# A change to a kernel

A Trainium2 kernel in raw Bass. Each change is traced through the code before it is run; then its result is given, and at the end why.

## The inputs

From the reference program:

~~~python
kernel_name = 'mk_gnn_ffn_d1_gnn_r8_b538a9'
_drawn_inputs = setup_inputs
def setup_inputs(seed: int=0):
    np.random.seed(seed)
    _w = jnp.asarray
    def _rec_inputs():
        import jax
        import jax.numpy as jnp
        _gk = jax.random.key(seed)
        x = -6.415e-05 + 1 * jax.random.normal(jax.random.fold_in(_gk, 1), (2500, 512), jnp.float32)
        src = jax.random.randint(jax.random.fold_in(_gk, 2), (80000,), 0, 2500, jnp.int32)
        dst = jax.random.randint(jax.random.fold_in(_gk, 3), (80000,), 0, 2500, jnp.int32)
        _o = jnp.argsort(dst, stable=True)
        src = src[_o]
        dst = dst[_o]
        return (x, src, dst)
    x, src, dst = _rec_inputs()
    def _L0_gnn_setup():
        import jax, jax.numpy as jnp
        import numpy as np
        N_NODES = 2500
        key = jax.random.key(seed)
        ks = jax.random.split(key, 6)
        d = 512
        E = 80000
        x = jax.random.normal(ks[0], (N_NODES, d), dtype=jnp.float32)
        edge_index = jax.random.randint(ks[1], (2, E), 0, N_NODES, dtype=jnp.int64)
        s = 1.0 / np.sqrt(d)
        W1 = jax.random.uniform(ks[2], (d, d), jnp.float32, -s, s)
        b1 = jax.random.uniform(ks[3], (d,), jnp.float32, -s, s)
        W2 = jax.random.uniform(ks[4], (d, d), jnp.float32, -s, s)
        b2 = jax.random.uniform(ks[5], (d,), jnp.float32, -s, s)
        return {'x': x, 'edge_index': edge_index, 'W1': W1, 'b1': b1, 'W2': W2, 'b2': b2}
    _L0_gnn_all = _L0_gnn_setup()
    _L0_gnn_in = {k: v for k, v in _L0_gnn_all.items() if k in ('W1', 'b1', 'W2', 'b2')}
    del _L0_gnn_all
    def _L0_ffn_setup():
        import jax, jax.numpy as jnp
        import numpy as np
        B, L, D, H, E, K = (8, 1024, 512, 256, 8, 2)
        SCALE = 0.02
        key = jax.random.key(seed)
        ks = jax.random.split(key, 6)
        return {'x': jax.random.normal(ks[0], (B, L, D), dtype=jnp.float32), 'Wg': jax.random.normal(ks[1], (D, E), dtype=jnp.float32) * SCALE, 'W1': jax.random.normal(ks[2], (E, D, H), dtype=jnp.float32) * SCALE, 'b1': jax.random.normal(ks[3], (E, H), dtype=jnp.float32) * SCALE, 'W2': jax.random.normal(ks[4], (E, H, D), dtype=jnp.float32) * SCALE, 'b2': jax.random.normal(ks[5], (E, D), dtype=jnp.float32) * SCALE}
    _L0_ffn_all = _L0_ffn_setup()
    _L0_ffn_in = {k: v for k, v in _L0_ffn_all.items() if k in ('Wg', 'W1', 'b1', 'W2', 'b2')}
    del _L0_ffn_all
    return {'x': x, 'src': src, 'dst': dst, 'L0_gnn_W1': _L0_gnn_in['W1'], 'L0_gnn_b1': _L0_gnn_in['b1'], 'L0_gnn_W2': _L0_gnn_in['W2'], 'L0_gnn_b2': _L0_gnn_in['b2'], 'L0_ffn_Wg': _L0_ffn_in['Wg'], 'L0_ffn_W1': _L0_ffn_in['W1'], 'L0_ffn_b1': _L0_ffn_in['b1'], 'L0_ffn_W2': _L0_ffn_in['W2'], 'L0_ffn_b2': _L0_ffn_in['b2']}
def setup_inputs(seed=0):
    import zlib
    import numpy as np
    out = dict(_drawn_inputs(seed))
    spreads = {}
    factors = {'L0_gnn_b1': 8.0, 'L0_gnn_b2': 3.601, 'L0_ffn_b1': 36.336, 'L0_ffn_b2': 6.562}
    for name, (base, spread) in spreads.items():
        noise = np.random.default_rng([zlib.crc32(name.encode()), seed]).standard_normal(out[name].shape)
        drawn = base * np.exp(spread * noise) if base else spread * noise
        out[name] = jnp.asarray(drawn.astype(out[name].dtype))
    for name, factor in factors.items():
        out[name] = (out[name] * factor).astype(out[name].dtype)
    return out
~~~

## The kernel

This version passes the check below. Parts that the changes do not touch are left out, as marked.

~~~python
from contextlib import ExitStack
import concourse.bass as bass
from concourse import mybir
F32 = mybir.dt.float32
F32R = mybir.dt.float32r
F16 = mybir.dt.float16
BF16 = mybir.dt.bfloat16
I32 = mybir.dt.int32
U32 = mybir.dt.uint32
ALU = mybir.AluOpType
ACT = mybir.ActivationFunctionType
AX = mybir.AxisListType
N, D, E = 2500, 512, 80000
P = 125
T = N // P
KC = D // 128
# ... lines 17 to 19 left out
W = 20
NW = N // W
MW = W * T
HW = W // 2
MH = MW // 2
KS = 4
# ... lines 26 to 28 left out
G = 5
GN = N // G
# ... lines 31 to 35 left out
RING = 4
NE, H, HC = 8, 256, 2
B = 256
# ... lines 39 to 41 left out
NT = 2 * (NB + 1)
# ... lines 43 to 49 left out
def gnn_moe(nc, x, src, dst, gW1, gb1, gW2, gb2, Wg, eW1, eb1, eW2, eb2, out):
    ctx = ExitStack()
    with ctx:
        def sem(name):
            return ctx.enter_context(nc.semaphore(name))
        def allocator(stack):
            return lambda name, shape, dt: stack.enter_context(nc.sbuf_tensor(name, shape, dt))
        edge_rows = nc.dram_tensor("edge_rows", [ROWS, 2 * CH], F32).ap()
        spans_d = nc.dram_tensor("spans_d", [2, NCH], F32).ap()
        xt_d = nc.dram_tensor("xt_d", [N, D], F32).ap()
# ... lines 60 to 63 left out
        ident = keep("ident", [128, 128], F32)
# ... lines 65 to 68 left out
        Wg_sb = keep("Wg_sb", [128, KC, NE], F32)
        logits = keep("logits", [P, T, NE], F32)
# ... lines 71 to 73 left out
        sb = allocator(graph)
# ... lines 75 to 84 left out
        general.close()
        counts = sb("counts", [128, 2, T, GN], BF16)
        gather = ExitStack()
# ... lines 88 to 93 stand in the diff
        b1_col = sb("b1_col", [128, KC], F32)
        b2_row = sb("b2_row", [P, D], F32)
        key_w = sb("key_w", [128, NW, SL, 2], F16)
# ... lines 97 to 103 left out
        sb = allocator(early)
# ... lines 105 to 131 left out
        sb = allocator(late)
        hT_hi = sb("hT_hi", [128, KC, GN], F32R)
        hT_lo = sb("hT_lo", [128, KC, GN], F32R)
# ... lines 135 to 142 stand in the diff
        graph.close()
        ffn = ExitStack()
        sb = allocator(ffn)
# ... lines 146 to 179 left out
        sb = allocator(route)
        before = sb("before", [P, P], F16)
# ... lines 182 to 204 left out
        sb = allocator(work)
# ... lines 206 to 217 left out
        psum = ctx.enter_context(nc.psum_tensor("psum", [128, 8, 512], F32))
        WIN, AGG, SM = 0, 2, 6
        names = (
            "dst_in src_in next_blank next_in x_in_a x_in_b x_in_c x_in_d w1_in w2_in small_in tables spans_ready keys_ready "
            "spans_out spans_in rows_out idx_ready gathered rows_turned rows_used stats_ready std_ready xn_ready xn_hi_ready "
# ... lines 223 to 229 stand in the diff
            "ew_in_a ew_in_b w_hi_ready w_lo_ready eb_in b2_in_a b2_in_b xg_in_a xg_in_b xg_in_c x_now_ready turned xT_hi_ready xT_ready up_done "
            "gelu_ready he_ready down_done y0_taken y1_taken y_scaled waits_known rows_free y_out_a y_out_b").split()
        S = {n: sem(n) for n in names}
# ... lines 233 to 240 stand in the diff
        b2_in = [S["b2_in_a"], S["b2_in_b"]]
        def stepper(eng, s):
            count = [0]
            def step(ins):
                ins.then_inc(s, 1)
                count[0] += 1
                eng.wait_ge(s, count[0])
# ... lines 248 to 253 left out
        def _(sp):
            for cut in CUTS:
                sp.dma_start(dst_i[cut], dst.rearrange("(p e) -> p e", p=P)[cut]).then_inc(S["dst_in"], 16)
            for cut in CUTS:
                sp.dma_start(src_i[cut], src.rearrange("(p e) -> p e", p=P)[cut]).then_inc(S["src_in"], 16)
# ... lines 259 to 265 left out
            for t in range(T):
                if t == 4:
# ... lines 268 to 272 left out
                    for cut in CUTS:
                        sp.dma_start(edge_rows[0:NCH, :].rearrange("(p c) e -> p (c e)", p=P)[cut],
                                     edge_rows_sb[cut].rearrange("p c a e -> p (c a e)")).then_inc(S["rows_out"], 16)
                    sp.wait_ge(S["spans_out"], 16)
                    sp.dma_start(spans_b[:], spans_d.rearrange("(o a) c -> o a c", o=1).broadcast_to([NW, 2, NCH])).then_inc(S["spans_in"], 16)
                if t >= 4:
                    sp.wait_ge(S["xn_ready"], t - 3)
                for cut in CUTS:
                    sp.dma_start(x_in[cut, t % 4], x_tiles[cut, t]).then_inc(x_in_sems[t % 4], 16)
            sp.wait_ge(S["range_ready"], 2)
            sp.dma_start(range_d[:, 2 * NW:], flag_i[:]).then_inc(S["range_out"], 16)
            sp.wait_ge(S["range_out"], 16)
            sp.dma_start(range_row[:, 2 * NW:], range_d[:, 2 * NW:]).then_inc(S["range_in"], 16)
            sp.wait_ge(S["range_in"], 16)
            flag = sp.value_load(range_row[0:1, 2 * NW:], min_val=0, max_val=1)
            with sp.If(flag > 0):
                sp.wait_ge(S["bounds_ready"], 1)
                sp.dma_start(range_d[0, 0:2 * NW].rearrange("(w a) -> w a", a=2), span_i[:]).then_inc(S["bounds_out"], 16)
                sp.wait_ge(S["bounds_out"], 16)
                sp.dma_start(range_row[:, 0:2 * NW], range_d[:, 0:2 * NW]).then_inc(S["bounds_in"], 16)
# ... lines 293 to 300 left out
            def store(g, tiles):
                for q in tiles:
                    n = 4 * g + q
# ... lines 304 to 311 stand in the diff
                if e >= 2:
                    sp.wait_ge(S["w_hi_ready"], e - 1)
                    sp.wait_ge(S["w_lo_ready"], e - 1)
                sp.dma_start(w_raw[:, e % 2, 0].rearrange("p (k h) -> p k h", k=KC),
                             eW1[e].rearrange("(k p) h -> p k h", p=128)).then_inc(ew_in[e % 2], 16)
# ... lines 317 to 334 stand in the diff
                if it < G:
                    sp.wait_ge(S["counts_ready"], WG * (it + 1))
                    with sp.If(flag > 0):
# ... lines 338 to 345 stand in the diff
            sp.dma_start(eb1_col[:], eb1.rearrange("e (k p) -> p (e k)", p=128), allow_slow_non_contiguous=True).then_inc(S["eb_in"], 16)
            load_expert(3)
            load_expert(4)
            def load_bias(k):
# ... lines 350 to 353 left out
                sp.dma_start(b2_now[:, k % 2], eb2[bass.ds(expert, 1), :].broadcast_to([128, D])).then_inc(b2_in[k % 2], 16)
# ... lines 355 to 379 left out
        def _(pool):
# ... lines 381 to 402 left out
            cols = self_cols[:].rearrange("p (w h) -> p w h", w=W)
# ... lines 404 to 408 left out
            pool.iota(win_base[:], pattern=[[MH, 2], [MW, NW]], base=0, channel_multiplier=0, **small).then_inc(S["tables"], 1)
# ... lines 410 to 425 left out
            def split_low(e):
                pool.wait_ge(ew_in[e % 2], 32 * (e // 2 + 1))
                pool.wait_ge(S["w_hi_ready"], e + 1)
                pool.tensor_tensor(w1_lo[e][:], w_raw[:, e % 2, 0].rearrange("p (k h) -> p k h", k=KC), w1_hi[e][:].bitcast(F32), ALU.subtract)
                pool.tensor_tensor(w2_lo[e][:], w_raw[:, e % 2, 1].rearrange("p (k h) -> p k h", k=HC), w2_hi[e][:].bitcast(F32), ALU.subtract)\
                    .then_inc(S["w_lo_ready"], 1)
            pool.wait_ge(S["small_in"], 48)
            for g in range(G):
                for m in range(KC):
                    pool.wait_ge(S["relu_ready"], 4 * g + m + 1)
                    if m == 0 and g >= 1:
                        pool.wait_ge(S["mlp2_done"], 4 * g)
# ... lines 438 to 451 stand in the diff
            pool.iota(iota_p[:], pattern=[[0, 1]], base=1, channel_multiplier=1, **small)
            pool.iota(lane[:].rearrange("p (k i) -> p k i", i=4), pattern=[[0, NT // 4], [128, 4]], base=N + 1, channel_multiplier=1, **small)
            pool.iota(landed_before[:].rearrange("p (k two) -> p k two", two=2), pattern=[[32, (NB + 1) // 2], [0, 2]], base=0,
# ... lines 455 to 461 left out
            pool.affine_select(out=goes_on[:], in_=goes_on[:], compare_op=ALU.is_gt, fill=0.0, base=0,
                               pattern=[[0, NE], [1, T]], channel_multiplier=0).then_inc(S["route_tables"], 1)
# ... lines 464 to 469 left out
            def add_rows(k):
                pool.wait_ge(S["rows_free"], k + 1)
                for i in range(2):
                    pool.wait_ge(S["y_scaled"], 2 * k + i + 1)
# ... lines 474 to 479 stand in the diff
            for k in range(NB):
                if k == 0:
# ... lines 482 to 486 left out
        def _(act):
            step = stepper(act, S["act_step"])
            for n, (raw, s) in enumerate(((gW1, S["w1_in"]), (gW2, S["w2_in"]))):
# ... lines 490 to 492 left out
                if n == 0:
                    act.dma_start(Wg_sb[:], Wg.rearrange("(k p) e -> p k e", p=128)).then_inc(S["small_in"], 16)
                    act.dma_start(b1_col[:], gb1.rearrange("(k p) -> p k", p=128), allow_slow_non_contiguous=True).then_inc(S["small_in"], 16)
                    act.dma_start(b2_row[:], gb2.rearrange("(o n) -> o n", o=1).broadcast_to([P, D])).then_inc(S["small_in"], 16)
                    act.wait_ge(S["tables"], 2)
                    for t in range(T):
                        act.wait_ge(S["stats_ready"], t + 1)
                        act.activation(std1[:, t:t + 1], mv1[:, t, 1:2], ACT.Sqrt, bias=eps_t[0:P, 0:1]).then_inc(S["std_ready"], 1)
                        if t >= 1:
                            act.wait_ge(S["xn_ready"], t)
                            act.activation(xn_hi[:, t - 1], xn[:, (t - 1) % 2], ACT.Copy).then_inc(S["xn_hi_ready"], 1)
                    act.wait_ge(S["xn_ready"], T)
# ... lines 505 to 553 stand in the diff
                            w = WG * it + WP * part + j
                            act.wait_ge(S["win_done"], w + 1)
                            if part == 0 and j == 0 and it >= 2:
                                act.wait_ge(S["agg_done"], it - 1)
                            place = W * (WP * part + j)
                            act.activation(counts[:, it % 2, :, place:place + W],
                                           psum[:, WIN + j % 2, 0:MW].rearrange("p (w h) -> p h w", w=W),
                                           ACT.Copy).then_inc(S["counts_ready"], 1)
                        if 0 <= it - 3 and (part, j) == (2, 2):
# ... lines 563 to 589 stand in the diff
                for i in range(2):
                    act.wait_ge(S["turned"], 2 * k + i + 1)
                    act.activation(xT_hi[:, :, i * 128:(i + 1) * 128], psum[:, i].rearrange("p (c n) -> p c n", c=KC), ACT.Copy)\
                       .then_inc(S["xT_hi_ready"], 1)
            def take_block(k):
                act.wait_ge(xg_in[k % XB], 32 * (k // XB + 1))
                if k >= 1:
                    act.wait_ge(S["turned"], 2 * k)
                act.activation(x_now[:], xg[:, k % XB], ACT.Copy).then_inc(S["x_now_ready"], 1)
# ... lines 599 to 622 left out
        def _(dve):
# ... lines 624 to 639 left out
            def normalise_end(t):
# ... lines 641 to 644 left out
                ins = dve.tensor_scalar(xn[:, t % 2], x_in[:, t % 4], mv1[:, t, 0:1], rstd1[:, t:t + 1],
                                        ALU.subtract, ALU.mult)
                ins.then_inc(S["xn_ready"], 1)
            def find_windows():
# ... lines 649 to 653 left out
                for a in range(2):
                    ins = dve.tensor_scalar(slot_i[:, a], slot_iota[:], first[:, a:a + 1], None, ALU.add)
# ... lines 656 to 689 left out
            with dve.If(flag > 0):
# ... lines 691 to 728 left out
                dve.wait_ge(S["gen_stored"], NW + 1)
            def one_hots(w):
                if w >= RING:
                    dve.wait_ge(S["win_done"], w - RING + 1)
                for hot, iota, value, width in ((hot_key, iota_key, key_w, MH), (hot_lo, iota_lo, lo_w, 128)):
                    shape = [128, SL, width // 2, 2]
                    ins = dve.tensor_tensor(hot[:, w % RING].rearrange("p s (n two) -> p s n two", two=2),
# ... lines 736 to 738 left out
                ins.then_inc(S["hot_ready"], 1)
            def split_sums(g):
                if g == 0:
                    dve.wait_ge(S["w_split"], 2)
                for c in range(KC):
                    dve.wait_ge(S["hT_hi_ready"], 4 * g + c + 1)
                    dve.tensor_tensor(hT_lo[:, c], psum[:, AGG + c, 0:GN], hT_hi[:, c].bitcast(F32), ALU.subtract)\
# ... lines 746 to 757 stand in the diff
                dve.wait_ge(S["std2_ready"], n + 1)
# ... lines 759 to 771 stand in the diff
                    dve.max(top[:, n], logits[:, n]).then_inc(S["top_ready"], 1)
                for q in tiles:
# ... lines 774 to 780 stand in the diff
                        if it < G:
                            one_hots(WG * it + WP * part + j)
                        if 0 <= it - 3 and (part, j) == (3, 3):
                            gate_take(it - 3, (0, 1))
                        if 0 <= it - 3 and (part, j) == (4, 2):
# ... lines 786 to 806 stand in the diff
            for c in range(2):
                ins = dve.tensor_tensor(chosen[:, c], experts, topf[:, c].rearrange("p (n o) -> p n o", o=1).broadcast_to([P, T, NE]),
                                        ALU.is_equal)
            step(ins)
            dve.tensor_tensor(either[:], chosen[:, 0], chosen[:, 1], ALU.add).then_inc(S["chosen_ready"], 1)
# ... lines 812 to 829 left out
            for c in range(2):
                ins = dve.tensor_tensor(picked[:, c], chosen[:, c], slot_of[:].rearrange("p e n -> p n e"), ALU.mult)
# ... lines 832 to 841 left out
            def pair_over(ap, rows, width):
                return ap.rearrange("p n (o two) -> p n o two", o=1).broadcast_to([P, rows, width // 2, 2])
            dve.tensor_copy(dest_tile16[:], twice(dest_tile[:]))
            step(dve.scalar_tensor_tensor(dest_row[:], twice(dest_tile[:]), -128.0, twice(dest[:]), ALU.mult, ALU.add))
# ... lines 846 to 851 stand in the diff
            for n in range(0, 2 * T, SPREAD):
                dve.tensor_tensor(pairs(at_row[:, n:n + SPREAD]), row_pairs(iota_128[:], SPREAD),
# ... lines 854 to 884 left out
            def turned_low(k):
                for i in range(2):
                    dve.wait_ge(S["xT_hi_ready"], 2 * k + i + 1)
                    part = slice(i * 128, (i + 1) * 128)
# ... lines 889 to 923 left out
        def _(pe):
            mm = pe.matmul
# ... lines 926 to 936 left out
            with pe.If(flag > 0):
                pe.wait_ge(S["rows_used"], SL)
                for n, (v, j) in enumerate((v, j) for v in range(2) for j in range(CPP)):
                    ins = pe.transpose(psum[:, AGG + n // 4, 128 * (n % 4):128 * (n % 4) + P], edge_rows_sb[:, j, v], ident[0:P, 0:P])
# ... lines 941 to 944 left out
                bank = psum[:, WIN, 0:MW]
                pe.wait_ge(S["bounds_in"], 16)
                with pe.Fori(0, NW) as w:
# ... lines 948 to 951 left out
                    with pe.Fori(start, end) as c:
                        n = pe.snap(visit, min_val=0, max_val=NW * NCH)
                        pe.wait_ge(S["gen_ready"], n + 1)
                        mm(bank, gen_lo[:], gen_key[:], start=False, stop=False).then_inc(S["gen_free"], 1)
# ... lines 956 to 958 left out
            def window(w, j):
                free = {0: w, 1: w - 1}.get(j, w - 1)
                if free > 0:
                    pe.wait_ge(S["counts_ready"], free)
# ... lines 963 to 969 left out
            def sums(g, part):
# ... lines 971 to 974 left out
                for t in range(TP * part, TP * part + TP):
# ... lines 976 to 978 left out
                    for n, half in enumerate((xn_hi, xn_lo)):
                        for c in range(KC):
                            ins = mm(psum[:, AGG + c, 0:GN], half[:, t, c * 128:(c + 1) * 128], counts[0:P, g % 2, t],
                                     start=(t == 0 and n == 0), stop=(t == T - 1 and n == 1))
                if part == PARTS - 1:
                    ins.then_inc(S["agg_main"], 1)
                    with pe.If(flag > 0):
                        pe.wait_ge(S["rest_in"], 16 * (g + 1))
                        for t in range(T):
                            for half in (xn_hi, xn_lo):
                                for c in range(KC):
                                    mm(psum[:, AGG + c, 0:GN], half[:, t, c * 128:(c + 1) * 128], counts[0:P, g % 2, t],
                                       start=False, stop=(t == T - 1 and half is xn_lo), skip_group_check=True)
# ... lines 992 to 1001 stand in the diff
                cols = slice(m * 128, (m + 1) * 128)
# ... lines 1003 to 1024 stand in the diff
                for q in tiles:
                    n = 4 * g + q
# ... lines 1027 to 1036 stand in the diff
            def gate(g, tiles):
                for q in tiles:
                    n = 4 * g + q
                    pe.wait_ge(S["xt_T_ready"], n + 1)
                    for c in range(KC):
# ... lines 1042 to 1049 stand in the diff
                            window(WG * it + WP * part + j, j)
                        if 0 <= it - 3:
                            if (part, j) == (2, 2):
                                gate_turn(it - 3, (0, 1))
                            if (part, j) == (3, 0):
# ... lines 1055 to 1069 stand in the diff
            mm(psum[0:P, 0, 0:T * NE], before[:], choices, start=True, stop=True)
            mm(psum[0:P, 1, 0:T * NE], ones16[:], choices, start=True, stop=True).then_inc(S["ranked"], 1)
            pe.wait_ge(S["parts_ready"], 2)
            for n in range(2 * T):
                if n % SPREAD == 0:
                    pe.wait_ge(S["spread_ready"], n // SPREAD + 1)
                ins = mm(psum[:, 2, 0:2 * NT], at_row[:, n], token_part[:, n].rearrange("p a s -> p (a s)"),
                         start=(n == 0), stop=(n == 2 * T - 1))
            ins.then_inc(S["spread_done"], 1)
            def turn(k):
                pe.wait_ge(S["x_now_ready"], k + 1)
                for i in range(2):
                    for c in range(KC):
                        ins = pe.transpose(psum[:, i, c * 128:(c + 1) * 128], x_now[:, i, c * 128:(c + 1) * 128], ident[:])
                    ins.then_inc(S["turned"], 1)
            pe.wait_ge(S["score_parts"], 2)
            for n in range(2 * T):
                ins = mm(psum[:, 6, 0:2 * NT], at_row[:, n], token_part[:, n].rearrange("p a s -> p (a s)"),
                         start=(n == 0), stop=(n == 2 * T - 1))
            ins.then_inc(S["score_spread"], 1)
# ... lines 1090 to 1093 left out
            for e in range(NE):
                end = pe.value_load(end_i[0:1, e:e + 1], min_val=1, max_val=NB)
                pe.wait_ge(S["w_lo_ready"], e + 1)
                with pe.Fori(start, end) as k:
                    pe.wait_ge(S["xT_ready"], k * 2 + 2)
                    trio = [(w1_hi, xT_hi), (w1_lo, xT_hi), (w1_hi, xT_lo)]
                    for m in range(HC):
                        cols = slice(m * 128, (m + 1) * 128)
                        for c in range(KC):
                            for i, (w_, x_) in enumerate(trio):
                                ins = mm(psum[:, 2 + m, 0:B], w_[e][:, c, cols], x_[:, c], start=(c == 0 and i == 0),
# ... lines 1105 to 1108 left out
                    for m in range(HC):
                        pe.wait_ge(S["he_ready"], k * 2 + (m + 1))
                        for i in range(2):
                            if m == 0:
                                pe.wait_ge((S["y0_taken"], S["y1_taken"])[i], k + 1)
                            for n, (h_, w_) in enumerate(trio):
                                ins = mm(psum[:, 4 + i, :], h_[:, m, i * 128:(i + 1) * 128], w_[e][:, m],
# ... lines 1116 to 1124 left out
                    pe.sem_inc(S["turned"], 2)
# ... lines 1126 to 1145 left out
~~~

## The check

Each version is built for the chip and then run in the instruction-level simulator with its race detector on. The run must end, and the outputs must be finite and agree with the reference within bounds. A version can fail by a data race, a semaphore race, a deadlock, NaN or inf, wrong values, a read of memory that it has not written, or a refusal by the build. The simulator fills memory that was never written with NaN and refuses most reads of bytes that still belong to an earlier tile. The race detector takes semaphore waits and drains, with what follows from them, as order. Queue order serves between TensorE's matmuls and transposes, except in the row-tile case below; on another engine it does not order a compute instruction's write after an earlier compute instruction's read, whatever the distance. It also counts as data races, when nothing orders them, two engines on one PSUM bank and 32-partition quadrant, reads included; two matmuls from different row tiles of one tiling mode into one bank and quadrant; and two Pool instructions in which different Q7 cores both read or both write the same 16 partitions, the cores being counted from each operand's start partition. A wait on an engine's compute instruction covers its earlier compute instructions. Most reads of SBUF or PSUM bytes last written under another tensor's name are refused, padding included.

## Change 1, to the kernel above

~~~diff
--- before.py
+++ after.py
@@ -88,6 +88,9 @@
         slot_rows = allocator(gather)("slot_rows", [NW, SL, 2 * CH], F32)
         dst_next = allocator(gather)("dst_next", [P, 2, CPP * CH], I32)
         gather.close()
+        turned = ExitStack()
+        gate_x = allocator(turned)("gate_x", [128, 4, KC * P], F32)
+        turned.close()
         hot_key = sb("hot_key", [128, RING, SL, MH], F16)
         hot_lo = sb("hot_lo", [128, RING, SL, 128], F16)
         W1_hi, W1_lo, W2_hi, W2_lo = (sb(n, [128, KC, D], F32R) for n in ("W1_hi", "W1_lo", "W2_hi", "W2_lo"))
@@ -135,8 +138,8 @@
         h1 = sb("h1", [128, 2, GN], F32)
         h1_hi = sb("h1_hi", [128, KC, GN], F32R)
         h1_lo = sb("h1_lo", [128, KC, GN], F32R)
-        x_res = sb("x_res", [P, 2, D], F32)
-        x2 = sb("x2", [P, 2, D], F32)
+        x_res = sb("x_res", [P, 4, D], F32)
+        x2 = sb("x2", [P, 4, D], F32)
         xt = sb("xt", [P, 4, D], F32)
         ln2 = sb("ln2", [P, 2, 10], F32)
         late.close()
@@ -223,7 +226,7 @@
             "xn_lo_ready w_split flaws_ready flaws_done range_ready range_out range_in bounds_step bounds_ready bounds_out bounds_in "
             "gen_cleared gen_turned gen_taken gen_free gen_ready gen_win gen_half gen_split gen_stored gen_saved counts_in rest_in "
             "hot_ready win_done counts_ready counts_final agg_main agg_done hT_hi_ready hT_ready mlp1_done relu_ready h1_split "
-            "mlp2_done x2_ready std2_ready xt_ready res_in_a res_in_b res_sum x2_out_a x2_out_b xt_turned xt_T_ready gate_done "
+            "mlp2_done x2_ready std2_ready xt_ready res_in_a res_in_b res_in_c res_in_d res_sum x2_out_a x2_out_b x2_out_c x2_out_d xt_turned xt_T_ready gate_done "
             "gate_taken top_ready topi_ready dve_step act_step pool_step "
             "spare_out x2_landed route_tables chosen_ready ranked slots_known at_tile_ready parts_ready spread_ready spread_done tokens_ready "
             "shifted_ready exp_ready score_parts score_spread targets_ready "
@@ -233,8 +236,8 @@
         block = ctx.enter_context(nc.Block())
         x_tiles = x.rearrange("(p t) d -> p t d", t=T)
         x_in_sems = [S["x_in_a"], S["x_in_b"], S["x_in_c"], S["x_in_d"]]
-        res_in = [S["res_in_a"], S["res_in_b"]]
-        x2_out = [S["x2_out_a"], S["x2_out_b"]]
+        res_in = [S["res_in_" + c] for c in "abcd"]
+        x2_out = [S["x2_out_" + c] for c in "abcd"]
         ew_in = [S["ew_in_a"], S["ew_in_b"]]
         xg_in = [S["xg_in_" + c] for c in "abc"]
         y_out = [S["y_out_a"], S["y_out_b"]]
@@ -304,8 +307,8 @@
                     rows = slice(n * P, (n + 1) * P)
                     sp.wait_ge(S["xt_ready"], n + 1)
                     for cut in CUTS:
-                        sp.dma_start(out[rows, :][cut], x2[cut, q % 2]).then_inc(x2_out[q % 2], 16)
-                        sp.dma_start(xt_d[rows, :][cut], xt[cut, q]).then_inc(x2_out[q % 2], 16)
+                        sp.dma_start(out[rows, :][cut], x2[cut, q]).then_inc(x2_out[q], 16)
+                        sp.dma_start(xt_d[rows, :][cut], xt[cut, q]).then_inc(x2_out[q], 16)
             def group_counts(n, g):
                 return counts[:, g % 2], counts_d[n, :, :, g * GN:(g + 1) * GN]
             def load_expert(e):
@@ -317,18 +320,12 @@
                 sp.dma_start(w_raw[:, e % 2, 1].rearrange("p (k h) -> p k h", k=HC),
                              eW2[e].rearrange("(k p) h -> p k h", p=128)).then_inc(ew_in[e % 2], 16)
             sp.dma_start(out[N:N + PAD, :], x[0:PAD, :]).then_inc(S["spare_out"], 16)
-            for it in range(G + 3):
+            for it in range(G + 1):
                 if 0 <= it - 3:
                     store(it - 3, (2, 3))
-                if it == G + 1:
-                    sp.wait_ge(S["agg_done"], G)
-                    load_expert(0)
-                    load_expert(1)
-                if 0 <= it - 2 < G:
+                if 0 <= it - 2:
                     store(it - 2, (0, 1))
-                if it == G + 1:
-                    load_expert(2)
-                if 0 <= it - 1 < G:
+                if 0 <= it - 1:
                     with sp.If(flag > 0):
                         sp.wait_ge(S["agg_main"], it)
                         sp.dma_start(*group_counts(1, it - 1)).then_inc(S["rest_in"], 16)
@@ -338,8 +335,14 @@
                         sp.dma_start(*group_counts(0, it)).then_inc(S["counts_in"], 16)
                         sp.wait_ge(S["counts_in"], 16 * (it + 1))
                     sp.sem_inc(S["counts_final"], 1)
-            for b in range(2):
-                sp.wait_ge(x2_out[b], 64 * 2 * G)
+            sp.wait_ge(S["agg_done"], G)
+            load_expert(0)
+            load_expert(1)
+            store(G - 2, (2, 3))
+            store(G - 1, range(4))
+            load_expert(2)
+            for q in range(4):
+                sp.wait_ge(x2_out[q], 64 * G)
             sp.wait_ge(S["spare_out"], 16)
             sp.sem_inc(S["x2_landed"], 1)
             sp.wait_ge(S["gate_done"], T)
@@ -438,14 +441,11 @@
                     pool.tensor_tensor(h1_lo[:, m], h1[:, m % 2], h1_hi[:, m].bitcast(F32), ALU.subtract)\
                         .then_inc(S["h1_split"], 1)
                 for q in range(4):
-                    pool.wait_ge(res_in[q % 2], 32 * (2 * g + q // 2 + 1))
-                    pool.tensor_tensor(x_res[:, q % 2], x_res[:, q % 2], b2_row[:], ALU.add).then_inc(S["res_sum"], 1)
-                    if g == G - 1 and q == 1:
-                        split_low(0)
-            for e in range(1, 3):
+                    pool.wait_ge(res_in[q], 32 * (g + 1))
+                    pool.tensor_tensor(x_res[:, q], x_res[:, q], b2_row[:], ALU.add).then_inc(S["res_sum"], 1)
+            for e in range(2):
                 split_low(e)
-            pool.wait_ge(S["x2_landed"], 1)
-            pool.wait_ge(S["gate_done"], T)
+            pool.wait_ge(S["mlp1_done"], 4 * G)
             pool.iota(iota_128[:], pattern=[[1, 128]], base=0, channel_multiplier=0, **small)
             pool.iota(iota_nt[:], pattern=[[1, NT]], base=0, channel_multiplier=0, **small)
             pool.iota(iota_n[:], pattern=[[0, 2], [1, T], [0, 2]], base=0, channel_multiplier=0, **small)
@@ -474,6 +474,8 @@
                     pool.indirect_dma_start(out=out[:, :], in_=y[:, k % 2, i], in_offset=None,
                                             out_offset=bass.IndirectOffsetOnAxis(ap=target_i[:, 2 * k + i:2 * k + i + 1], axis=0),
                                             compute_op=ALU.add).then_inc(y_out[k % 2], 16)
+            split_low(2)
+            pool.wait_ge(S["x2_landed"], 1)
             pool.wait_ge(S["tokens_ready"], 1)
             for k in range(XB):
                 gather(k)
@@ -505,49 +507,61 @@
                     act.activation(xn_hi[:, T - 1], xn[:, (T - 1) % 2], ACT.Copy).then_inc(S["xn_hi_ready"], 1)
             act.wait_ge(S["small_in"], 48)
             def load_residual(g, q):
-                n = 4 * g + q
-                if n >= 2:
-                    act.wait_ge(S["x2_ready"], n - 1)
+                if g >= 1:
+                    act.wait_ge(S["x2_ready"], 4 * (g - 1) + q + 1)
                 for cut in CUTS:
-                    act.dma_start(x_res[cut, q % 2], x[n * P:(n + 1) * P, :][cut]).then_inc(res_in[q % 2], 16)
+                    act.dma_start(x_res[cut, q], x[(4 * g + q) * P:(4 * g + q + 1) * P, :][cut]).then_inc(res_in[q], 16)
             def std2s(g, tiles):
                 for q in tiles:
                     act.wait_ge(S["x2_ready"], 4 * g + q + 1)
                     act.activation(ln2[:, q % 2, 8:9], ln2[:, q % 2, 7:8], ACT.Sqrt, bias=eps_t[0:P, 0:1])\
                        .then_inc(S["std2_ready"], 1)
-                    if q < 2:
-                        load_residual(g, q + 2)
             def gate_rows(g, tiles):
                 for q in tiles:
                     n = 4 * g + q
                     act.wait_ge(S["xt_turned"], n + 1)
-                    if q == 0 and g + 1 < G:
+                    if q == 0:
                         act.wait_ge(S["h1_split"], 4 * (g + 2))
                     if q >= 2:
                         act.wait_ge(S["gate_done"], n - 1)
                     act.activation(h1[:, q % 2], psum[:, SM + q % 2, 0:KC * P], ACT.Copy).then_inc(S["xt_T_ready"], 1)
+            def last_gate_rows(g, q):
+                n = 4 * g + q
+                act.wait_ge(S["xt_turned"], n + 1)
+                if g == G - 1:
+                    act.wait_ge(S["gate_done"], n - 3)
+                act.activation(gate_x[:, q], psum[:, WIN + q % 2, 0:KC * P], ACT.Copy).then_inc(S["xt_T_ready"], 1)
             def split_high(e):
                 act.wait_ge(ew_in[e % 2], 32 * (e // 2 + 1))
                 act.activation(w1_hi[e][:], w_raw[:, e % 2, 0].rearrange("p (k h) -> p k h", k=KC), ACT.Copy)
                 act.activation(w2_hi[e][:], w_raw[:, e % 2, 1].rearrange("p (k h) -> p k h", k=HC), ACT.Copy).then_inc(S["w_hi_ready"], 1)
-            for it in range(G + 3):
+            def sums_high(g):
+                act.wait_ge(S["agg_done"], g + 1)
+                for c in range(KC):
+                    if c == 0 and g >= 1:
+                        act.wait_ge(S["mlp1_done"], 4 * g)
+                    act.activation(hT_hi[:, c], psum[:, AGG + c, 0:GN], ACT.Copy).then_inc(S["hT_hi_ready"], 1)
+            def relu(g, m, bank):
+                act.wait_ge(S["mlp1_done"], 4 * g + m + 1)
+                if 4 * g + m >= 2:
+                    act.wait_ge(S["h1_split"], 4 * g + m - 1)
+                if m < 2 and g >= 2:
+                    act.wait_ge(S["gate_done"], 4 * (g - 1))
+                if m == 0 and g >= 1:
+                    act.wait_ge(S["mlp2_done"], 4 * g)
+                for half in (h1[:, m % 2], h1_hi[:, m]):
+                    ins = act.activation(half, psum[:, bank, 0:GN], ACT.Relu, bias=b1_col[:, m:m + 1])
+                ins.then_inc(S["relu_ready"], 1)
+            for it in range(G + 1):
                 g = it - 2
                 for part in range(PARTS):
-                    if 0 <= g < G and part == 0:
+                    if 0 <= g and part == 0:
                         if g == 0:
                             act.wait_ge(S["w_split"], 2)
-                        act.wait_ge(S["agg_done"], g + 1)
-                        for c in range(KC):
-                            if c == 0 and g >= 1:
-                                act.wait_ge(S["mlp1_done"], 4 * g)
-                            act.activation(hT_hi[:, c], psum[:, AGG + c, 0:GN], ACT.Copy).then_inc(S["hT_hi_ready"], 1)
-                    if part == 0 and 0 <= g - 1 < G:
+                        sums_high(g)
+                    if part == 0 and 0 <= g - 1:
                         std2s(g - 1, (2, 3))
-                        if g == G:
-                            split_high(2)
-                    if g == G - 1 and part in (2, 3):
-                        split_high(part - 2)
-                    if part == 4 and 0 <= g < G:
+                    if part == 4 and 0 <= g:
                         std2s(g, (0, 1))
                     for j in range(WP):
                         if it < G:
@@ -563,27 +577,36 @@
                             gate_rows(it - 3, (0, 1))
                         if 0 <= it - 3 and (part, j) == (3, 0):
                             gate_rows(it - 3, (2, 3))
-                    if 0 <= g < G:
+                    if 0 <= g:
                         for m in mlp1_chunks(part):
-                            act.wait_ge(S["mlp1_done"], 4 * g + m + 1)
-                            if 4 * g + m >= 2:
-                                act.wait_ge(S["h1_split"], 4 * g + m - 1)
-                            if m < 2 and g >= 2:
-                                act.wait_ge(S["gate_done"], 4 * (g - 1))
-                            if m == 0 and g >= 1:
-                                act.wait_ge(S["mlp2_done"], 4 * g)
-                            for half in (h1[:, m % 2], h1_hi[:, m]):
-                                ins = act.activation(half, psum[:, SM + m % 2, 0:GN], ACT.Relu, bias=b1_col[:, m:m + 1])
-                            ins.then_inc(S["relu_ready"], 1)
+                            relu(g, m, SM + m % 2)
                         if part == 2:
-                            load_residual(g, 0)
-                            load_residual(g, 1)
-            act.wait_ge(S["x2_landed"], 1)
-            split_high(3)
+                            for q in range(4):
+                                load_residual(g, q)
+            sums_high(G - 1)
+            std2s(G - 2, (2, 3))
+            for q in range(4):
+                load_residual(G - 1, q)
+            for m in range(4):
+                relu(G - 1, m, (WIN, WIN + 1, SM, SM + 1)[m])
+            for q in range(4):
+                last_gate_rows(G - 2, q)
+            split_high(0)
+            std2s(G - 1, (0,))
+            split_high(1)
+            std2s(G - 1, (1, 2))
+            last_gate_rows(G - 1, 0)
+            std2s(G - 1, (3,))
+            for q in range(1, 4):
+                last_gate_rows(G - 1, q)
+            split_high(2)
             act.wait_ge(S["shifted_ready"], 1)
             act.activation(shifted[:], shifted[:], ACT.Exp)
             act.activation(share[:], share[:], ACT.Exp).then_inc(S["exp_ready"], 1)
+            act.wait_ge(S["gate_done"], T)
+            split_high(3)
             split_high(4)
+            act.wait_ge(S["x2_landed"], 1)
             act.wait_ge(S["at_tile_ready"], 1)
             act.activation(token_part[:, :, 0], at_tile[:], ACT.Copy, scale=iota_p[:]).then_inc(S["parts_ready"], 1)
             def turned_high(k):
@@ -746,12 +769,13 @@
                        .then_inc(S["hT_ready"], 1)
             def residual(g, q):
                 n = 4 * g + q
+                bank = AGG + q if g == G - 1 else SM + q % 2
                 dve.wait_ge(S["mlp2_done"], n + 1)
                 dve.wait_ge(S["res_sum"], n + 1)
-                if n >= 2:
-                    dve.wait_ge(x2_out[q % 2], 64 * (2 * g + q // 2))
-                step(dve.tensor_tensor(x2[:, q % 2], psum[0:P, SM + q % 2, :], x_res[:, q % 2], ALU.add))
-                step(dve.bn_stats(ln2[:, q % 2, 0:6], x2[:, q % 2]))
+                if g >= 1:
+                    dve.wait_ge(x2_out[q], 64 * g)
+                step(dve.tensor_tensor(x2[:, q], psum[0:P, bank, :], x_res[:, q], ALU.add))
+                step(dve.bn_stats(ln2[:, q % 2, 0:6], x2[:, q]))
                 dve.bn_aggr(ln2[:, q % 2, 6:8], ln2[:, q % 2, 0:6]).then_inc(S["x2_ready"], 1)
             def residual_end(g, q):
                 n = 4 * g + q
@@ -759,13 +783,14 @@
                 if g >= 1:
                     dve.wait_ge(S["xt_turned"], n - 3)
                 step(dve.reciprocal(ln2[:, q % 2, 9:10], ln2[:, q % 2, 8:9]))
-                dve.tensor_scalar(xt[:, q], x2[:, q % 2], ln2[:, q % 2, 6:7], ln2[:, q % 2, 9:10],
+                dve.tensor_scalar(xt[:, q], x2[:, q], ln2[:, q % 2, 6:7], ln2[:, q % 2, 9:10],
                                   ALU.subtract, ALU.mult).then_inc(S["xt_ready"], 1)
             def gate_take(g, tiles):
+                base = WIN if g >= G - 2 else SM
                 for q in tiles:
                     n = 4 * g + q
                     dve.wait_ge(S["gate_done"], n + 1)
-                    dve.tensor_copy(logits[:, n], psum[0:P, SM + q % 2, 0:NE]).then_inc(S["gate_taken"], 1)
+                    dve.tensor_copy(logits[:, n], psum[0:P, base + q % 2, 0:NE]).then_inc(S["gate_taken"], 1)
                 for q in tiles:
                     n = 4 * g + q
                     dve.wait_ge(S["gate_taken"], n + 1)
@@ -774,7 +799,7 @@
                     n = 4 * g + q
                     dve.wait_ge(S["top_ready"], n + 1)
                     dve.max_index(topi[:, n], top[:, n], logits[:, n]).then_inc(S["topi_ready"], 1)
-            for it in range(G + 3):
+            for it in range(G + 1):
                 g = it - 2
                 for part in range(PARTS):
                     for j in range(WP):
@@ -786,21 +811,32 @@
                             gate_take(it - 3, (2, 3))
                         if j == RING - 1:
                             if part == 0:
-                                if 0 <= g < G:
+                                if 0 <= g:
                                     split_sums(g)
-                                if 0 <= g - 1 < G:
+                                if 0 <= g - 1:
                                     for q in (2, 3):
                                         residual(g - 1, q)
                                     for q in (2, 3):
                                         residual_end(g - 1, q)
-                            elif 0 <= g < G and part == 4:
+                            elif 0 <= g and part == 4:
                                 for q in (0, 1):
                                     residual(g, q)
                                 for q in (0, 1):
                                     residual_end(g, q)
+            split_sums(G - 1)
+            for q in (2, 3):
+                residual(G - 2, q)
+            for q in (2, 3):
+                residual_end(G - 2, q)
+            for q in range(4):
+                gate_take(G - 2, (q,))
+            for q in range(4):
+                residual(G - 1, q)
+                residual_end(G - 1, q)
+            for q in range(4):
+                gate_take(G - 1, (q,))
             def over(ap, shape):
                 return ap.broadcast_to(shape)
-            dve.wait_ge(S["x2_landed"], 1)
             dve.wait_ge(S["topi_ready"], T)
             step(dve.tensor_copy(topf[:], topi[:, :, 0:2].rearrange("p n c -> p c n")))
             experts = iota_e[:].rearrange("p (o e) -> p o e", o=1).broadcast_to([P, T, NE])
@@ -846,6 +882,7 @@
             dve.tensor_tensor(pairs(at_tile[:]), row_pairs(iota_nt[:], 2 * T), pair_over(dest_tile16[:], 2 * T, NT),
                               ALU.is_equal).then_inc(S["at_tile_ready"], 1)
             dve.wait_ge(S["at_tile_ready"], 1)
+            dve.wait_ge(S["x2_landed"], 1)
             dve.tensor_tensor(pairs(token_part[:, :, 1]), pairs(at_tile[:]),
                               pair_over(iota_n[:].rearrange("p c n two -> p (c n) two"), 2 * T, NT), ALU.mult)\
                .then_inc(S["parts_ready"], 1)
@@ -992,10 +1029,16 @@
                     mm(psum[0:127, AGG + KC - 1, 0:MW], self_row[:, 128:255], self_cols[:], start=False, stop=True,
                        skip_group_check=True).then_inc(S["agg_done"], 1)
             def mlp1(g, m):
+                bank = (WIN, WIN + 1, SM, SM + 1)[m] if g == G - 1 else SM + m % 2
                 if m == 0:
                     pe.wait_ge(S["hT_ready"], 4 * (g + 1))
                     pe.wait_ge(S["w_split"], 1)
-                if m >= 2:
+                if g == G - 1:
+                    if m == 0:
+                        pe.wait_ge(S["counts_ready"], NW)
+                    if m >= 2:
+                        pe.wait_ge(S["x2_ready"], 4 * g + m - 3)
+                elif m >= 2:
                     pe.wait_ge(S["relu_ready"], 4 * g + m - 1)
                 elif g >= 1:
                     pe.wait_ge(S["x2_ready"], 4 * g + m - 1)
@@ -1003,22 +1046,24 @@
                 trio = [(W1_hi, hT_hi), (W1_lo, hT_hi), (W1_hi, hT_lo)]
                 for k in range(KC):
                     for n, (w_, h_) in enumerate(trio):
-                        ins = mm(psum[:, SM + m % 2, 0:GN], w_[:, k, cols], h_[:, k], start=(k == 0 and n == 0),
+                        ins = mm(psum[:, bank, 0:GN], w_[:, k, cols], h_[:, k], start=(k == 0 and n == 0),
                                  stop=(k == KC - 1 and n == 2))
                 ins.then_inc(S["mlp1_done"], 1)
             def mlp2(g, q):
+                bank = AGG + q if g == G - 1 else SM + q % 2
                 if q == 0:
                     pe.wait_ge(S["h1_split"], 4 * (g + 1))
                     pe.wait_ge(S["w_split"], 2)
-                if q >= 2:
-                    pe.wait_ge(S["x2_ready"], 4 * g + q - 1)
-                elif g >= 1:
-                    pe.wait_ge(S["gate_taken"], 4 * (g - 1) + q + 3)
+                if g < G - 1:
+                    if q >= 2:
+                        pe.wait_ge(S["x2_ready"], 4 * g + q - 1)
+                    elif g >= 1:
+                        pe.wait_ge(S["gate_taken"], 4 * (g - 1) + q + 3)
                 rows = slice(q * P, (q + 1) * P)
                 trio = [(h1_hi, W2_hi), (h1_hi, W2_lo), (h1_lo, W2_hi)]
                 for k in range(KC):
                     for n, (h_, w_) in enumerate(trio):
-                        ins = mm(psum[0:P, SM + q % 2, :], h_[:, k, rows], w_[:, k], start=(k == 0 and n == 0),
+                        ins = mm(psum[0:P, bank, :], h_[:, k, rows], w_[:, k], start=(k == 0 and n == 0),
                                  stop=(k == KC - 1 and n == 2))
                 ins.then_inc(S["mlp2_done"], 1)
             def gate_turn(g, tiles):
@@ -1027,10 +1072,8 @@
                     pe.wait_ge(S["xt_ready"], n + 1)
                     if q >= 2:
                         pe.wait_ge(S["gate_taken"], n - 1)
-                    elif g + 1 < G:
+                    else:
                         pe.wait_ge(S["relu_ready"], 4 * (g + 1) + q + 3)
-                    elif g + 1 == G:
-                        pe.wait_ge(S["x2_ready"], 4 * G)
                     for c in range(KC):
                         ins = pe.transpose(psum[:, SM + q % 2, c * P:(c + 1) * P], xt[:, q, c * 128:(c + 1) * 128], ident[0:P, 0:P])
                     ins.then_inc(S["xt_turned"], 1)
@@ -1042,8 +1085,25 @@
                         ins = mm(psum[0:P, SM + q % 2, 0:NE], h1[:, q % 2, c * P:(c + 1) * P], Wg_sb[:, c],
                                  start=(c == 0), stop=(c == KC - 1))
                     ins.then_inc(S["gate_done"], 1)
+            def last_gate_turn(g, q):
+                n = 4 * g + q
+                pe.wait_ge(S["xt_ready"], n + 1)
+                if g == G - 2 and q < 2:
+                    pe.wait_ge(S["relu_ready"], 4 * (G - 1) + q + 1)
+                else:
+                    pe.wait_ge(S["gate_taken"], n - 1)
+                for c in range(KC):
+                    ins = pe.transpose(psum[:, WIN + q % 2, c * P:(c + 1) * P], xt[:, q, c * 128:(c + 1) * 128], ident[0:P, 0:P])
+                ins.then_inc(S["xt_turned"], 1)
+            def last_gate(g, q):
+                n = 4 * g + q
+                pe.wait_ge(S["xt_T_ready"], n + 1)
+                for c in range(KC):
+                    ins = mm(psum[0:P, WIN + q % 2, 0:NE], gate_x[:, q, c * P:(c + 1) * P], Wg_sb[:, c],
+                             start=(c == 0), stop=(c == KC - 1))
+                ins.then_inc(S["gate_done"], 1)
             pe.wait_ge(S["small_in"], 48)
-            for it in range(G + 3):
+            for it in range(G + 1):
                 for part in range(PARTS):
                     for j in range(WP):
                         if it < G:
@@ -1055,15 +1115,30 @@
                                 gate_turn(it - 3, (2, 3))
                             if (part, j) == (3, 3):
                                 gate(it - 3, (2, 3))
-                    if 0 <= it - 1 < G:
+                    if 0 <= it - 1:
                         sums(it - 1, part)
-                    if 0 <= it - 2 < G:
+                    if 0 <= it - 2:
                         for m in mlp1_chunks(part):
                             mlp1(it - 2, m)
                         for q in mlp2_tiles(part):
                             mlp2(it - 2, q)
                     if 0 <= it - 3 and part == 2:
                         gate(it - 3, (0, 1))
+            for m in range(4):
+                mlp1(G - 1, m)
+            for q in (0, 2):
+                last_gate_turn(G - 2, q)
+                last_gate_turn(G - 2, q + 1)
+                last_gate(G - 2, q)
+                last_gate(G - 2, q + 1)
+            for q in range(3):
+                mlp2(G - 1, q)
+            last_gate_turn(G - 1, 0)
+            mlp2(G - 1, 3)
+            last_gate(G - 1, 0)
+            for q in range(1, 4):
+                last_gate_turn(G - 1, q)
+                last_gate(G - 1, q)
             pe.wait_ge(S["chosen_ready"], 1)
             pe.wait_ge(S["route_tables"], 1)
             choices = either[:].rearrange("p n e -> p (n e)")
~~~

### Trace

Step 1, the hunks.
- SBUF: `gate_x` [128, 4, KC*P] F32 (8000 bytes per partition) sits in a closed stack where `hot_key` then begins. `x_res` and `x2` go from 2 slots to 4, adding 8192 bytes.
- Semaphores: `res_in` and `x2_out` become four each.
- SP: stores use slot q; the loop ends at G; loads of experts 0 to 2 and the last stores follow it.
- Pool: residual sums by q; `split_low` and the iotas move; the iotas wait on `mlp1_done`; `x2_landed` moves later.
- ACT: residual loads by slot; `last_gate_rows`, `sums_high`, `relu`; a flat tail.
- DVE: group 4 reads banks AGG+q; gates of groups 3 and 4 read WIN; `x2_landed` moves later.
- PE: `mlp1` of group 4 on banks 0, 1, 6, 7; `mlp2` on 2 to 5; last gates on 0, 1.

Constants: G=5, NW=125, WIN=0, AGG=2, SM=6. The final-wait change from 64·2·5 on two semaphores to 64·5 on four implies two cuts: 32 per residual load, 64 per store.

Step 2, `gate_x` over `hot_key`. Can a one-hot still be read when ACT writes `gate_x`? ACT runs `act.wait_ge(S["win_done"], w + 1)` for every window up to 124 before its tail, so PE has finished every `hot_key` and `hot_lo` read, and the DVE writes preceded those. Does it reach past the hot tensors? Their sum is 2624·SL bytes; a mean of 640 edges per window needs SL of at least 5 on 128 partitions, so 13120 bytes cover 8000. Bytes under the new name: ACT writes all KC*P columns of slot q before `xt_T_ready`, and `last_gate` waits `n + 1`. The transposes fill all 500 columns on 128 partitions first.

Step 3, slots of `x_res` and `x2`.
- g=0: no wait, and nothing earlier of those names.
- g=2, q=3: the load waits `x2_ready` 8, that is residual(1,3) finished reading slot 3. Pool waits 32·3 on `res_in[3]`; only three loads can have contributed, since load g=3 waits for x2_ready 12. No ambiguous wait.
- g=4: waits 13 to 16, met by DVE's residual(3,·).

For `x2[:, q]`, DVE waits `x2_out[q]` ≥ 64·g. Exactly g stores have been issued on it, and each covers both `x2` and `xt` of slot q, so the `xt` rewrite is covered too. At g=4, q=2 the value 256 needs store(3,2), which SP issues after experts 0 and 1; those have no slot wait. Final 64·5=320 is right.

Step 4, PE, the start of the tail. mlp1(4,0) writes bank 0. Earlier reader: ACT's count copies, closed by `counts_ready` ≥ 125, which also covers bank 1. m=2 writes bank 6 and waits x2_ready 15, meaning residual(3,2) has read it; m=3 waits 16 for bank 7. Gates of group 2 were taken before mlp2(3,0) and mlp2(3,1) through `gate_taken` 11 and 12. Does PE wait on something behind itself? residual(3,2) needs mlp2_done 15, issued in trip it=5, and hT_ready 20 comes from ACT `sums_high(4)` and DVE `split_sums(4)`, which open both tails.

Step 5, gates of group 3. turn(3,0) writes bank 0 after relu_ready 17, turn(3,1) bank 1 after 18: the ReLU reads of those banks are over. turn(3,2) waits gate_taken 13, turn(3,3) 14. PE order is turn 0, turn 1, gate 0, gate 1, turn 2, so 13 comes from gate(3,0), already issued. DVE's `gate_take(G - 2, (q,))` goes one tile at a time, so no circular wait. `gate_x` is used instead of `h1`, so relu(4,m<2) needs only gate_done 12; `h1` is then free of gate readers.

Step 6, mlp2 of group 4 has no per-bank wait. Are banks 2 to 5 still being read? ACT and DVE read them in `sums_high` and `split_sums`; mlp1(4,0) earlier on PE waited hT_ready 20, which follows both. DVE's residual(4,q) takes bank AGG+q under mlp2_done 17+q.

Step 7, the crossed tail for cycles.
- PE: mlp2 0 to 2, turn(4,0), mlp2(4,3), gate(4,0), then turn and gate for 1 to 3.
- ACT: rows(3,·), split 0, std 16, split 1, std 17 and 18, rows(4,0), std 19, rows 1 to 3, split 2.
- DVE: residual and end for 0 to 3, then takes.

turn(4,0) needs xt_ready 17, from std 16 after split_high(0), whose load SP issued after agg_done. Its gate_taken 15 is n=14, bank 0. mlp2(4,3) lets DVE reach residual(4,3); std 19 is ahead of rows(4,1). turn(4,2) needs gate_taken 17, taken after residual_end(4,3), which needs only xt_turned 16. ACT's rows(4,q) wait gate_done n-3, so `gate_x[:, q]` of group 3 was read. No cycle.

Step 8, `ln2` with two slots. residual(4,2) rewrites columns that residual_end(4,0) read in `tensor_scalar`, on DVE itself, where queue order does not serve. The `step` waits inside residual(4,1) and (4,2) cover the earlier instruction. ACT's read of column 7 for tile 16 is closed by std2_ready 17 in residual_end(4,0).

load_expert(2) waits w_hi_ready 1 and w_lo_ready 1: split_high(0) and Pool's split_low(0), after Pool's group loop, whose inputs include load_residual(4,·), issued before relu, and ACT's relu(4,·). split_low(2) precedes Pool's `x2_landed` wait and needs w_hi_ready 3; ACT supplies it without Pool. load_expert(4) needs w_lo_ready 3, supplied. ACT's exponential precedes split_high(3); the printed DVE lines before its x2_landed wait do not show a need for expert 3.

Step 10, overlays. `graph.close()` puts the FFN tensors over graph memory, and iotas, `chosen`, `before` and w1_hi now may be written while `x2`, `xt` or `gate_x` live. Those allocations (lines 146 to 217) are left out, so offsets cannot be formed. The printed waits are selective: iotas after mlp1_done 20, split_high(3) after gate_done T, token_part after x2_landed. No printed line shows an overlap. Likewise the early tensors under the 8 KiB growth and the SBUF total.

Step 11, later PSUM. The rank matmuls write banks 0 and 1 after chosen_ready, behind all gate takes on DVE. Bank 2 for the spread was read by residual(4,0), earlier on DVE. Bank 6 was last read by relu(4,2), before the transposes PE waited for. Closed. At four more semaphores, nothing printed suggests the 256 of the Trainium skill's overview are exceeded.

Step 12, weighing. No fault follows from the printed lines. The riskiest new access is the ACT write of `gate_x` over the one-hot bytes, closed by `act.wait_ge(S["win_done"], w + 1)`; the remaining risk is a data race through the unseen FFN overlays. The forecast is a pass.

Verdict before the run: it passes the check (chance of passing: 80 in 100).

### Result

The version passed the check.

## Why change 1 passed

A near version deadlocked:

~~~text
DeadlockException: Deadlock detected!
simulate(): machine quiescent with 58 timeline(s) still parked — deadlock:
  core 0 I-1289: parked on SemWait { wait: SyncWait { sync_type: semaphore, id: 157, ant_name: Some("relu_ready"), wait_mode: sem_ge_imm, wait_value: Some(19), wait_reg: None }, receive_overhead_ns: 35 }
  core 0 I-2340: parked on SemWait { wait: SyncWait { sync_type: semaphore, id: 156, ant_name: Some("mlp1_done"), wait_mode: sem_ge_imm, wait_value: Some(19), wait_reg: None }, receive_overhead_ns: 4 }
[cut]
~~~

From that version to this one:

~~~diff
--- before.py
+++ after.py
@@ -1038,5 +1038,5 @@
                         pe.wait_ge(S["counts_ready"], NW)
                     if m >= 2:
-                        pe.wait_ge(S["x2_ready"], 4 * g + m - 1)
+                        pe.wait_ge(S["x2_ready"], 4 * g + m - 3)
                 elif m >= 2:
                     pe.wait_ge(S["relu_ready"], 4 * g + m - 1)
~~~

The easiest place to break is the flat tail on PE. In `mlp1(4, 2)` and `mlp1(4, 3)`, banks 6 and 7 may be overwritten only after DVE's `residual(3, 2)` and `residual(3, 3)` have read them. `pe.wait_ge(S["x2_ready"], 4 * g + m - 3)` gives 15 and 16, which are exactly those residuals. They need `mlp2_done` 15 and 16, from `mlp2(3, 2)` and `mlp2(3, 3)`, which PE issues in the loop's last trip before the tail.

The near version asked for `4 * g + m - 1`, which is 17 at m=2. That increment comes from `residual(4, 0)`, which waits for `mlp2_done` 17. `mlp2(4, 0)` stands behind `mlp1(4, 2)` in PE's program, so PE waited for its own later work.

The two visible parked waits fit. `mlp1_done` 19 is the wait of ACT's `relu(4, 2)`, and `relu_ready` 19 is Pool's `4 * g + m + 1` at g=4, m=2. PE's own parked wait is likely in the cut part. The deciding rule comes from the code: a wait on an in-order queue must not need an instruction placed later on it. The simulator pass settles nothing about the chip (not run).

The trace in hindsight. Step 4 decided it: it asked whether PE waits on something behind itself and traced `x2_ready` 15 to `mlp2_done` 15 in trip it=5.

Step 5's "needs only gate_done 12" is false: `relu(4, 0)` also waits `mlp1_done` 17, `h1_split` 15 and `mlp2_done` 16. Step 7's "needs only xt_turned 16" is false: `residual_end(4, 3)` also waits `std2_ready` 20, from ACT after `last_gate_rows(4, 0)`. That needs `xt_turned` 17, and PE issues that turn before `mlp2(4, 3)`, so no cycle forms.

Step 9's "ACT supplies it without Pool" is false: `split_high(2)` waits for expert 2's load, which SP issues only after `w_lo_ready` 1 from Pool's `split_low(0)`. That instruction stands before `split_low(2)` on Pool, so no cycle forms there either.

Steps 2 (the size of SL), 9 (DVE's need for expert 3) and 10 (overlays and space) rested on left-out lines. The pass shows the checker found no race, deadlock or space refusal there.

To carry over. When a pipelined loop's last trips are flattened and PSUM banks are reassigned, recompute each wait value for the new bank's previous reader, and check that every instruction of the waiting engine that the wait needs, directly or through other engines' waits, stands earlier on that engine's own queue.
